# A change to a kernel

A Trainium2 kernel in raw Bass. Each change is traced through the code before it is run; then its result is given, and at the end why.

## The inputs

From the reference program:

~~~python
kernel_name = 'mk_xattn_ffn_d2_seqx_r4_407cd9'
~~~

The reference program's inputs, by name, type and shape:

~~~text
x: float32 [2, 1024, 256]
ctx_1024: float32 [2, 77, 256]
L0_xattn_w_q: float32 [256, 256]
L0_xattn_w_kv: float32 [256, 32]
L0_xattn_w_concat: float32 [256, 256]
L0_ffn_router_w: float32 [8, 256]
L0_ffn_gate_w: float32 [8, 1024, 256]
L0_ffn_up_w: float32 [8, 1024, 256]
L0_ffn_down_w: float32 [8, 256, 1024]
L1_xattn_Wq: float32 [256, 256]
L1_xattn_bq: float32 [256]
L1_xattn_Wk: float32 [256, 256]
L1_xattn_bk: float32 [256]
L1_xattn_Wv: float32 [256, 256]
L1_xattn_bv: float32 [256]
L1_ffn_gate_w: float32 [8, 256]
L1_ffn_w1: float32 [8, 256, 256]
L1_ffn_w2: float32 [8, 256, 256]
L1_ffn_w3: float32 [8, 256, 256]
L1_ffn_w1s: float32 [1, 256, 256]
L1_ffn_w2s: float32 [1, 256, 256]
L1_ffn_w3s: float32 [1, 256, 256]
~~~

## The kernel

This version passes the check below. Parts that the changes do not touch are left out, as marked.

~~~python
import numpy as np
import concourse.bass as bass
from concourse import mybir
from contextlib import ExitStack
P = 128
D = 256
KC = D // P
BATCH, SEQ, NKEY = 2, 1024, 77
NT = BATCH * SEQ // P
GT = 4
NG = NT // GT
GW = GT * P
# ... lines 13 to 22 left out
FIRST = [sum(BLOCKS_OF[:u]) for u in range(NU + 1)]
NBLK = FIRST[NU]
UNIT = [u for u in range(NU) for _ in range(BLOCKS_OF[u])]
LAG = 3
SG = FIRST[HG]
# ... lines 28 to 30 left out
FT = 256
# ... lines 32 to 34 left out
SPAN = (2, 2, 1, 2, 2, 1, 2, 1) * 3
T0 = len(SPAN)
# ... lines 37 to 39 left out
SLOT = [SPAN[:t].count(2) if SPAN[t] == 2 else PAIRS + SPAN[:t].count(1) for t in range(T0)]
# ... lines 41 to 46 left out
WB = 1024
# ... lines 48 to 63 left out
def build_program(nc, A):
# ... lines 65 to 68 left out
    with ctx:
# ... lines 70 to 84 left out
        tile_b = sb("tile_b", [P, 2, T0, E - 1])
# ... lines 86 to 104 left out
        lgT = sb("lgT", [E, GW])
# ... lines 106 to 110 left out
        tb_hi = sb("tb_hi", [P, NG, KC, GW], f32r)
        def norm_set(n, x, t_hi, t_lo):
            d = {k: sb(f"{k}_{n}", shape) for k, shape in (("st", [P, GT, 6]), ("mv", [P, GT, 2]), ("rs", [P, GT]))}
            d.update(x=x, t_hi=t_hi, t_lo=t_lo)
            d.update({k: sem(f"n{n}_{k}") for k in ("var", "rstd", "xn", "mm", "hi", "lo")})
            return d
        na = norm_set("a", sb("x_a", [P, GT, D]), sb("t_hi_a", [P, KC, GW], f32r), sb("t_lo_a", [P, KC, GW], f32r))
        nb = norm_set("b", xnb[:, 0:GT, :], tb_hi[:, 0, :, :], tb_hi[:, 1, :, :])
# ... lines 119 to 141 left out
        cmp_s = sb("cmp_s", [P, 2, T0, E - 1])
        eid_b = sb("eid_b", [P, 2, T0])
# ... lines 144 to 168 left out
        wq_hi, wq_lo = sb("wq_hi", [P, KC, D], f32r, a0), sb("wq_lo", [P, KC, D], f32r, a0)
        wraw2 = xnb[0:UK, GT + 4 * KC:GT + 4 * KC + HG, :]
        wc_hi, wc_lo = sb("wc_hi", [UK, HG, D], f32r, a0), sb("wc_lo", [UK, HG, D], f32r, a0)
        q_hi, q_lo = sb("q_hi", [UM, HG, GW], f32r, a0), sb("q_lo", [UM, HG, GW], f32r, a0)
        p32 = sb("p32", [P, 3, GW], f32, a0)
        p_hi, p_lo = sb("p_hi", [P, 4, GW], f32r, a0), sb("p_lo", [P, 4, GW], f32r, a0)
        top_t = sb("top_t", [P, 2, GT, HU], f32, a0)
        den = sb("den", [HU, 2, GW], f32, a0)
        rec = sb("rec", [P, 2, GT, HU], f32, a0)
        wide = sb("wide", [P, 2, GT, UK], f32, a0)
        rb = sb("rb", [UK, 2, GW], f32, a0)
        a32 = sb("a32", [UK, 2, GW], f32, a0)
        k_hi, k_lo = sb("k_hi", [UM, BATCH, UW], f32r, a0), sb("k_lo", [UM, BATCH, UW], f32r, a0)
        v_hi, v_lo = sb("v_hi", [P, BATCH, NW, UM], f32r, a0), sb("v_lo", [P, BATCH, NW, UM], f32r, a0)
        a_hi = sb("a_hi", [UK, 2, HG, GW], f32r, a0)
# ... lines 184 to 190 left out
        a_lo = sb("a_lo", [UK, 2, HG, GW], f32r, a0)
# ... lines 192 to 198 left out
        xr = sb("xr", [P, 2, 2, D])
        xe_hi, xe_lo = sb("xe_hi", [P, 2, KC, FT], f32r), sb("xe_lo", [P, 2, KC, FT], f32r)
# ... lines 201 to 208 left out
        sT = sb("sT", [NKEY, GW], f32, t1)
# ... lines 210 to 212 left out
        w_hi, w_lo = sb("w_hi", [P, NB0, WB], f32r), sb("w_lo", [P, NB0, WB], f32r)
        def shared_weights(w):
            return w[:, G0:NB0, :].rearrange("p b n -> p (b n)")[:, 0:3 * KC * D].rearrange("p (w c n) -> p w c n", w=3, c=KC)
        ws_hi, ws_lo = shared_weights(w_hi), shared_weights(w_lo)
        ohb = [w[:, 0:G0, :].rearrange("p b n -> p (b n)").rearrange("p (c t q) -> p c t q", c=2, t=NT) for w in (w_lo, w_hi)]
# ... lines 218 to 229 left out
        ps = ctx.enter_context(nc.psum_tensor("ps", [P, 8, 512], f32))
# ... lines 231 to 243 left out
        def route_sems(n):
            return {k: sem(f"r{n}_{k}") for k in ("sub", "exp", "msk", "mm", "hot", "inv", "eid", "tab")}
# ... lines 246 to 253 left out
        def ffn_sems(n):
            d = {k: sem(f"f{n}_{k}") for k in ("w_hi", "w_lo", "xt_mm", "xt_hi", "xt_lo", "gu_mm",
                                               "silu", "h_mul", "h_hi", "h_lo", "d_mm", "y_ok")}
            d.update({k: [sem(f"f{n}_{k}{p}") for p in range(2)] for k in ("x_in", "y_st")})
            return d
        f0, f1 = ffn_sems(0), ffn_sems(1)
# ... lines 260 to 264 left out
        def mm(out, w, x, start, stop):
            return nc.tensor.matmul(out, w, x, start=start, stop=stop, skip_group_check=True)
# ... lines 267 to 284 left out
        def rows(t, g):
            return t[ds(g * GW, GW), :].rearrange("(t p) d -> p t d", p=P)
# ... lines 287 to 337 left out
        for t in range(T0):
            after, on = t > 0 and SPAN[t - 1] == 1, t + 1 < T0
# ... lines 340 to 346 left out
        def halves(t, half=None):
            return sum(SPAN[:t]) + (SPAN[t] if half is None else half + 1)
# ... lines 349 to 355 left out
        def _(sp):
# ... lines 357 to 390 left out
            sp.wait_ge(f0["w_lo"], NB0 * T0)
# ... lines 392 to 395 left out
            for p in range(2):
                sp.wait_ge(f0["y_st"][p], moved(T0 - 2 + p))
# ... lines 398 to 427 left out
        def _(pool):
# ... lines 429 to 483 left out
            g.iota(tile_b[:, 1, PAIRS:T0, :], pattern=[[-1, SINGLES], [0, E - 1]], base=SINGLES - 1, channel_multiplier=0, **io)
            g.iota(tile_b[:, 0, 0:PAIRS, :], pattern=[[2, PAIRS], [0, E - 1]], base=0, channel_multiplier=0, **io)
            link(g.iota(tile_b[:, 0, PAIRS:T0, :], pattern=[[1, SINGLES], [0, E - 1]], base=2 * PAIRS, channel_multiplier=0, **io))
# ... lines 487 to 504 left out
            for b in range(SG * (NG + 2)):
                gr, st = divmod(b, SG)
# ... lines 507 to 545 left out
            for t in range(T0):
                if t + 2 < T0:
# ... lines 548 to 550 left out
                pool.wait_ge(f0["y_ok"], halves(t))
# ... lines 552 to 588 left out
            for t in range(ST):
# ... lines 590 to 592 left out
                pool.wait_ge(f1["y_ok"], 2 * t + 2)
# ... lines 594 to 597 left out
        def _(act):
# ... lines 599 to 606 left out
            copy(wq_hi[:, :, :], wraw[:, :, :]).then_inc(ws0_hi, 1)
# ... lines 608 to 653 left out
            for b in range(SG * (NG + 2)):
                g, st = divmod(b, SG)
# ... lines 656 to 710 left out
            def w0_hi(t, b):
                act.wait_ge(w_in[b], 16 * (t + 1))
                copy(w_hi[:, b, :], wr[:, b, :]).then_inc(f0["w_hi"], 1)
            def x_hi(f, t, p=0):
                act.wait_ge(f["xt_mm"], t + 1)
                copy(xe_hi[:, p, :, :].rearrange("p c n -> p (c n)"), ps[:, 6 + p, :]).then_inc(f["xt_hi"], 1)
            def x_hi0(t):
                n = SPAN[t] * P
                act.wait_ge(f0["xt_mm"], t + 1)
                copy(xe_hi[:, t % 2, :, 0:n], ps[:, 6 + t % 2, 0:KC * n].rearrange("p (c n) -> p c n", c=KC)
                     ).then_inc(f0["xt_hi"], 1)
            def y0(t):
# ... lines 723 to 726 left out
                for half in range(SPAN[t]):
                    act.wait_ge(f0["d_mm"], halves(t, half))
                    s.activation(ye[:, t % 2, half, :], ps[:, 4 + half, 0:D], ACT.Copy,
                                 scale=mw_t[:, SLOT[t]:SLOT[t] + 1]).then_inc(f0["y_ok"], 1)
            def pair0(t):
                after, more = t > 0 and SPAN[t - 1] == 1, t + 1 < T0
# ... lines 733 to 758 left out
            def single0(t):
                on = t + 1 < T0
# ... lines 761 to 781 left out
            for t in range(T0):
                (single0, pair0)[SPAN[t] - 1](t)
            y0(T0 - 1)
# ... lines 785 to 819 left out
            def normed_hi(g):
                for c in range(KC):
                    act.wait_ge(nb["mm"], KC * (NG + g) + c + 1)
                    copy(tb_hi[:, g, c, :], ps[:, 6 + c, :]).then_inc(nb["hi"], 1)
# ... lines 824 to 886 left out
            def w1_hi(i, p, b):
                act.wait_ge(w_in[2 * p + b], 16 * (T0 + i + 1))
                n = WB if b == 0 else WB // 2
                copy(w_hi[:, 2 * p + b, 0:n], wr[:, 2 * p + b, 0:n]).then_inc((f1["w_hi"], wd_hi)[b], 1)
            def y1(i, p, first=False):
# ... lines 892 to 894 left out
                for half in range(2):
                    act.wait_ge(f1["d_mm"], 2 * t + half + 1)
                    copy(ye[:, p, half, :], ps[:, 4 + half, 0:D]).then_inc(f1["y_ok"], 1)
# ... lines 898 to 932 left out
        def _(dve):
# ... lines 934 to 981 left out
            sub(wq_lo[:, :, :], wraw[:, :, :], wq_hi[:, :, :]).then_inc(ws0_lo, 1)
# ... lines 983 to 1076 left out
            for b in range(SG * (NG + 2)):
                g, st = divmod(b, SG)
# ... lines 1079 to 1159 left out
            def place(n, r):
# ... lines 1161 to 1215 left out
                if n == 0:
                    link(v.tensor_tensor(cmp_s[:, :, :, :], tile_b[:, :, :, :],
                                         cum_b[:, :, 0:E - 1].rearrange("p k (o e) -> p k o e", o=1
                                                                        ).to_broadcast([P, 2, T0, E - 1]), ALU.is_ge))
                    link(v.tensor_reduce(eid_b[:, :, :], cmp_s[:, :, :, :], AX.X, ALU.add))
                    link(v.tensor_tensor(eid_f[:, 0:T0], eid_b[:, 0, :], eid_b[:, 1, :], ALU.min))
# ... lines 1222 to 1260 left out
            def w0_lo(t, b):
                dve.wait_ge(f0["w_hi"], parted(t, b))
                sub(w_lo[:, b, :], wr[:, b, :], w_hi[:, b, :]).then_inc(f0["w_lo"], 1)
            def x_lo(f, t, p=0):
                dve.wait_ge(f["xt_hi"], t + 1)
                sub(xe_lo[:, p, :, :].rearrange("p c n -> p (c n)"), ps[:, 6 + p, :],
                    xe_hi[:, p, :, :].rearrange("p c n -> p (c n)")).then_inc(f["xt_lo"], 1)
            def x_lo0(t):
                n = SPAN[t] * P
                dve.wait_ge(f0["xt_hi"], t + 1)
                sub(xe_lo[:, t % 2, :, 0:n], ps[:, 6 + t % 2, 0:KC * n].rearrange("p (c n) -> p c n", c=KC),
                    xe_hi[:, t % 2, :, 0:n]).then_inc(f0["xt_lo"], 1)
# ... lines 1273 to 1303 left out
            def single0(t):
                on = t + 1 < T0
# ... lines 1306 to 1325 left out
            for t in range(T0):
# ... lines 1327 to 1379 left out
            def normed_lo(g):
                for c in range(KC):
                    dve.wait_ge(nb["hi"], KC * (NG + g) + c + 1)
                    sub(tb_lo[g][:, c, :], ps[:, 6 + c, :], tb_hi[:, g, c, :]).then_inc(nb["lo"], 1)
# ... lines 1384 to 1454 left out
            def w1_lo(t, p, b):
                dve.wait_ge((f1["w_hi"], wd_hi)[b], t + 1)
                n = WB if b == 0 else WB // 2
                sub(w_lo[:, 2 * p + b, 0:n], wr[:, 2 * p + b, 0:n], w_hi[:, 2 * p + b, 0:n]
# ... lines 1459 to 1497 left out
        def _(pe):
# ... lines 1499 to 1504 left out
                    ins.then_inc(n["mm"], 1)
            def w3(wh, wl, xh, xl, cols_w, cols_x):
                return [(wh[:, c, cols_w], wl[:, c, cols_w], xh[:, c, cols_x], xl[:, c, cols_x]) for c in range(KC)]
            pe.wait_ge(c_in, 32)
            pe.wait_ge(wk_ok, 1)
            for c in range(KC):
                ins = mm(ps[0:UK, 0, 0:BATCH * NKEY], wk_rep[:, c, :], ctxT[:, c, :], c == 0, c == KC - 1)
            ins.then_inc(k_mm, 1)
            def block_rows():
                pe.wait_ge(ctx_ok, 1)
                for b in range(BATCH):
                    for j in range(NW):
                        at, w = (b * NW + j) * DH, min(P, UW - P * j)
                        for c in range(KC):
                            ins = mm(ps[0:w, 1, at:at + DH], ctx_rep[:, c, b, P * j:P * j + w], wkv[:, c, DH:2 * DH],
                                     c == 0, c == KC - 1)
                ins.then_inc(v_mm, 1)
            pe.wait_ge(ident_ok, 1)
            def layer1_rows():
                pe.wait_ge(l1_in, 96)
                for e in range(KC):
                    for c in range(KC):
                        ins = mm(ps[:, 0, e * D:e * D + BATCH * NKEY], w1k[:, c, e * P:(e + 1) * P], ctxT[:, c, :],
                                 c == 0, c == KC - 1)
                ins.then_inc(kp_mm, 1)
            def layer1_values():
                for b in range(BATCH):
                    out = ps[0:NKEY, 1, b * D:(b + 1) * D]
                    mm(out, ones[0:1, 0:NKEY], bv[:, :], True, False)
                    for c in range(KC):
                        ins = mm(out, ctxT[:, c, b * NKEY:(b + 1) * NKEY], w1v[:, c, :], False, c == KC - 1)
                ins.then_inc(v1_mm, 1)
            def layer1_keys():
                for b in range(BATCH):
                    for e in range(KC):
                        mm(ps[0:NKEY, 0, BATCH * NKEY + b:BATCH * NKEY + b + 1], kpT[:, e, b * NKEY:(b + 1) * NKEY], bq[:, e:e + 1],
                           e == 0, e == KC - 1)
                for c in range(KC):
                    for e in range(KC):
                        ins = mm(ps[:, 0, c * D:c * D + BATCH * NKEY], w1qT[:, e, c * P:(c + 1) * P], kpT[:, e, :], e == 0, e == KC - 1)
                    ins.then_inc(g_mm, 1)
            def turn_rows(g):
                pe.wait_ge(na["xn"], g + 1)
                for c in range(KC):
                    bank_free(pe, "x", KC * g + c + 1)
                    for j in range(GT):
                        ins = T.transpose(ps[:, bank_of("x", KC * g + c + 1), j * P:(j + 1) * P],
                                          na["x"][:, j, c * P:(c + 1) * P], ident[:, :])
                    ins.then_inc(na["mm"], 1)
            def queries(u):
                t, k, c0_ = na, HEADS_OF[u] * DH, (u % HG) * UK
                pe.wait_ge(na["lo"], KC * (u // HG + 1))
                bank_free(pe, "q", u + 1)
                mm3(ps[0:k, bank_of("q", u + 1), :],
                    w3(wq_hi, wq_lo, t["t_hi"], t["t_lo"], slice(c0_, c0_ + k), slice(0, GW))).then_inc(q_mm, 1)
            def rough_scores(u, j):
                k, n = HEADS_OF[u] * DH, HEADS_OF[u] * NKEY
                pe.wait_ge(q_hs, u + 1)
                bank_free(pe, "m", GT * u + j + 1)
                mm(ps[:, bank_of("m", GT * u + j + 1), 0:n], q_hi[0:k, u % HG, j * P:(j + 1) * P],
                   k_hi[0:k, batch_of(u // HG), 0:n], True, True).then_inc(mx_mm, 1)
            def turn_max(u):
                h = HEADS_OF[u]
                pe.wait_ge(mx_ok, GT * (u + 1))
                bank_free(pe, "t", u + 1)
                for j in range(GT):
                    ins = T.transpose(ps[0:h, bank_of("t", u + 1), j * P:(j + 1) * P], top_t[:, u % 2, j, 0:h], ident[:, :])
                ins.then_inc(mt_mm, 1)
            def turn_sums(u):
                h = HEADS_OF[u]
                pe.wait_ge(dn_ok, u + 1)
                bank_free(pe, "d", u + 1)
                for j in range(GT):
                    ins = T.transpose(ps[:, bank_of("d", u + 1), j * h:(j + 1) * h], den[0:h, u % 2, j * P:(j + 1) * P],
                                      ident[0:h, 0:h])
                ins.then_inc(dt_mm, 1)
            def spread(u):
                h = HEADS_OF[u]
                pe.wait_ge(wd_ok, u + 1)
                for j in range(GT):
# ... lines 1585 to 1590 stand in the diff
                    bank_free(pe, "y", KC * g + c + 1)
                    for j in range(GT):
                        ins = T.transpose(ps[:, bank_of("y", KC * g + c + 1), j * P:(j + 1) * P],
                                          nb["x"][:, j, c * P:(c + 1) * P], ident[:, :])
                    ins.then_inc(nb["mm"], 1)
            def concat(g, half):
                if g == 0 and half == 0:
                    pe.wait_ge(ws0_lo, 2)
                pe.wait_ge(a_ls, HG * (g + 1))
                bank_free(pe, "c", 2 * g + half + 1)
                for j in range(2):
                    out = ps[:, bank_of("c", 2 * g + half + 1), j * D:(j + 1) * D]
                    for hg in range(HG):
                        k, at = HEADS_OF[hg] * DH, slice((2 * half + j) * P, (2 * half + j + 1) * P)
                        mm(out, a_hi[0:k, g % 2, hg, at], wc_hi[0:k, hg, :], hg == 0, False)
                        mm(out, a_hi[0:k, g % 2, hg, at], wc_lo[0:k, hg, :], False, False)
                        ins = mm(out, a_lo[0:k, g % 2, hg, at], wc_hi[0:k, hg, :], False, hg == HG - 1)
                ins.then_inc(cc_mm, 1)
            def scores(b):
                u = UNIT[b]
                j = b - FIRST[u]
                w, bt = width(u, j), batch_of(u // HG)
                if b >= 2:
                    pe.wait_ge(p_ex, b - 1)
                if j == 0:
                    pe.wait_ge(q_ls, u + 1)
                    pe.wait_ge(mt_ok, u + 1)
                out, cols = ps[0:w, b % 2, :], slice(P * j, P * j + w)
                mm(out, k_hi[:, bt, cols], q_hi[:, u % HG, :], True, False)
                mm(out, k_lo[:, bt, cols], q_hi[:, u % HG, :], False, False)
                mm(out, k_hi[:, bt, cols], q_lo[:, u % HG, :], False, True).then_inc(s_mm, 1)
            def values(b):
                u = UNIT[b]
                j = b - FIRST[u]
                w, bt = width(u, j), batch_of(u // HG)
                pe.wait_ge(p_ls, b + 1)
                if j == 0 and u >= 2:
                    pe.wait_ge(a_ok, u - 1)
                out, last = ps[0:UM, 3 + u % 2, :], b == FIRST[u + 1] - 1
                mm(out, v_hi[0:w, bt, j, :], p_hi[0:w, b % 4, :], j == 0, False)
                mm(out, v_lo[0:w, bt, j, :], p_hi[0:w, b % 4, :], False, False)
                mm(out, v_hi[0:w, bt, j, :], p_lo[0:w, b % 4, :], False, last).then_inc(pv_mm, 1)
            turn_rows(0)
            block_rows()
            pe.wait_ge(ws0_lo, 1)
            queries(0)
            pe.wait_ge(kv_hi, 1)
            for j in range(GT):
                rough_scores(0, j)
            queries(1)
            turn_max(0)
            for j in range(GT):
                rough_scores(1, j)
            pe.wait_ge(kv_lo, 1)
            def logits(L, n, k, bank_):
                if L == 0:
                    bank_free(pe, "l", k + 1)
                pe.wait_ge(n["lo"], KC * (k + 1))
                mm3(ps[0:E, bank_, :], [(rw_hi[:, L, c, :], rw_lo[:, L, c, :], n["t_hi"][:, c, :], n["t_lo"][:, c, :])
                                        for c in range(KC)]).then_inc(lt_mm, 1)
            def logits_back(L, g, bank_):
                pe.wait_ge(lt_cp, L * NG + g + 1)
                alone(pe)
                for j in range(GT):
                    ins = T.transpose(ps[:, bank_, j * E:(j + 1) * E], lgT[:, j * P:(j + 1) * P], ident[0:E, 0:E])
                ins.then_inc(lg_mm, 1)
            for b in range(SG * (NG + 2)):
                g, st = divmod(b, SG)
                if b < NBLK:
                    scores(b)
                if LAG <= b < NBLK + LAG:
                    values(b - LAG)
                if b == NBLK + LAG:
                    pe.wait_ge(p_ex, NBLK)
                    layer1_rows()
                if b == NBLK + LAG + 1:
                    layer1_values()
                if b == NBLK + LAG + 2:
                    pe.wait_ge(kp_sb, KC)
                    layer1_keys()
                if st == 0 and 1 <= g <= NG:
                    turn_sums(HG * g - 2)
                if st == 1 and g < NG:
                    turn_max(HG * g + 1)
                    queries(HG * g + 2)
                if st == 1 and 1 <= g <= NG:
                    spread(HG * g - 2)
                if st in (2, 3) and g < NG:
                    for j in (0, 1):
                        rough_scores(HG * g + 2, 2 * (st - 2) + j)
                if st == 2 and g + 1 < NG:
                    turn_rows(g + 1)
                if st == 3 and 1 <= g <= NG:
                    turn_sums(HG * g - 1)
                if st == 4 and 1 <= g <= NG:
                    spread(HG * g - 1)
                if st == 4 and g >= 2:
                    turn_normed(g - 2)
                if st == 5 and g < NG:
                    turn_max(HG * g + 2)
                if st == 5 and g + 1 < NG:
                    queries(HG * g + 3)
                if st in (6, 7) and g + 1 < NG:
                    for j in (0, 1):
                        rough_scores(HG * g + 3, 2 * (st - 6) + j)
                if st == 6 and g >= 2:
                    logits(0, nb, g - 2, bank_of("l", g - 1))
                if st == 7 and g < NG:
                    turn_sums(HG * g)
                if st == 7 and g >= 2:
                    logits_back(0, g - 2, bank_of("l", g - 1))
                if st == 8 and g + 1 < NG:
                    queries(HG * g + 4)
                if st == 8 and g < NG:
                    spread(HG * g)
                if st == 9 and g + 1 < NG:
                    turn_max(HG * g + 3)
                if st in (9, 10) and g + 1 < NG:
                    for j in (0, 1):
# ... lines 1710 to 1715 stand in the diff
                mm(ps[:, b, 0:P], upperb[:, :], m2, True, True)
                mm(ps[:, b, P:2 * P], onesb[:, :], m2, True, True).then_inc(r["mm"], 1)
            def invert(r, n, b, w):
                for t in range(NT):
                    if t % GT == 0:
                        pe.wait_ge(r["hot"], t // GT + 1)
# ... lines 1722 to 1731 stand in the diff
                        ins = T.transpose(ps[:, 6 + p, c * FT + half * P:c * FT + (half + 1) * P],
                                          xr[:, p, half, c * P:(c + 1) * P], ident[:, :])
                ins.then_inc(f["xt_mm"], 1)
            def transpose0(t):
                pe.wait_ge(f0["x_in"][t % 2], moved(t))
                n = SPAN[t] * P
                for c in range(KC):
                    for half in range(SPAN[t]):
                        ins = T.transpose(ps[:, 6 + t % 2, c * n + half * P:c * n + (half + 1) * P],
                                          xr[:, t % 2, half, c * P:(c + 1) * P], ident[:, :])
                ins.then_inc(f0["xt_mm"], 1)
            def gate_up(wb, bg, bu, p):
                for which, bk_ in ((0, bg), (1, bu)):
                    for j in range(2):
                        cols = [slice(c * 512 + which * 256 + j * P, c * 512 + which * 256 + (j + 1) * P) for c in range(KC)]
                        ins = mm3(ps[:, bk_, j * FT:(j + 1) * FT],
                                  [(w_hi[:, wb, cols[c]], w_lo[:, wb, cols[c]], xe_hi[:, p, c, :], xe_lo[:, p, c, :])
                                   for c in range(KC)])
                return ins
            def down(k, half, wb, start, stop, row=None):
                q, j = k // 2 if row is None else row, k % 2
                out, hs = ps[:, 4 + half, 0:D], slice(half * P, (half + 1) * P)
                ws = slice((k % 4) * D, (k % 4 + 1) * D)
                mm(out, h_hi[:, q, j, hs], w_hi[:, wb, ws], start, False)
                mm(out, h_hi[:, q, j, hs], w_lo[:, wb, ws], False, False)
                return mm(out, h_lo[:, q, j, hs], w_hi[:, wb, ws], False, stop)
            def gate_up0(t, q):
                pe.wait_ge(f0["xt_lo"], t + 1)
                pe.wait_ge(f0["w_lo"], parted(t, q))
                if t and (q < 2 or SPAN[t] == 1):
                    pe.wait_ge(f0["h_mul"], G0 * (t - 1) + ((2, 4) if SPAN[t - 1] == 1 else (3, 4) if SPAN[t] == 2 else (3, 3, 4, 4))[q])
                if SPAN[t] == 2:
                    if q >= 2:
                        pe.wait_ge(f0["h_mul"], G0 * t + q - 1)
                    ins = gate_up(q, q % 2, 2 + q % 2, t % 2)
                else:
                    cols = [slice(c * 512, (c + 1) * 512) for c in range(KC)]
                    ins = mm3x(ps[:, (0, 2, 1, 3)[q], :],
                               [(xe_hi[:, t % 2, c, 0:P], xe_lo[:, t % 2, c, 0:P], w_hi[:, q, cols[c]], w_lo[:, q, cols[c]])
                                for c in range(KC)])
                ins.then_inc(f0["gu_mm"], 1)
            def turn_h(t, k):
                pe.wait_ge(f0["h_mul"], G0 * t + 2 * k + 2)
                if k == 0:
                    pe.wait_ge(f0["y_ok"], halves(t - 1))
                for j in range(GT):
                    ins = T.transpose(ps[:, (5, 6 + t % 2)[k], j * P:(j + 1) * P], hf[:, k, j * P:(j + 1) * P], ident[:, :])
                ins.then_inc(ht_mm, 1)
            def down_single(t, part):
                pe.wait_ge(f0["w_lo"], parted(t, G0 + part))
                pe.wait_ge(f0["h_lo"], parts_of(t, part))
                for k in range(GT * part, GT * (part + 1)):
                    hs, ws = slice((k % GT) * P, (k % GT + 1) * P), slice((k % GT) * D, (k % GT + 1) * D)
                    hh, hl = (h[:, part, :, :].rearrange("p c n -> p (c n)")[:, hs] for h in (h_hi, h_lo))
                    mm(ps[:, 4, 0:D], hh, w_hi[:, G0 + part, ws], k == 0, False)
                    mm(ps[:, 4, 0:D], hh, w_lo[:, G0 + part, ws], False, False)
                    ins = mm(ps[:, 4, 0:D], hl, w_hi[:, G0 + part, ws], False, k == 7)
                if part:
                    ins.then_inc(f0["d_mm"], 1)
            def pair0(t):
                for q in range(G0):
                    gate_up0(t, q)
                    if q == 0 and t and SPAN[t - 1] == 1:
                        down_single(t - 1, 1)
                transpose0(t + 1)
                if t:
                    pe.wait_ge(f0["y_ok"], halves(t - 1))
                for part in (range(0, 6), range(6, 8)):
                    for half in range(2):
                        for k in part:
                            pe.wait_ge(f0["w_lo"], parted(t, G0 + k // 4))
                            pe.wait_ge(f0["h_lo"], parts_of(t, k // 2))
                            ins = down(k, half, G0 + k // 4, k == 0, k == 7)
                        if k == 7:
                            ins.then_inc(f0["d_mm"], 1)
            def single0(t):
                for q in range(3):
                    gate_up0(t, q)
                turn_h(t, 0)
                gate_up0(t, 3)
                if t + 1 < T0:
                    transpose0(t + 1)
                down_single(t, 0)
                turn_h(t, 1)
            transpose0(0)
            for t in range(T0):
                (single0, pair0)[SPAN[t] - 1](t)
            down_single(T0 - 1, 1)
            pe.wait_ge(wss_lo, 1)
            pe.wait_ge(vg_lo, 2 + KC)
            def turn_centred(g):
                b = 3 * (g % 2)
                if g >= 2:
                    pe.wait_ge(x3_ok, GT * (g - 1))
                transpose_group(na, NG + g, b)
            def scores1(g):
                bt = batch_of(g)
                pe.wait_ge(na["lo"], KC * (NG + g + 1))
                mm3(ps[0:KP, 3 * (g % 2) + 2, :], [(g_hi[:, c, bt, :], g_lo[:, c, bt, :], na["t_hi"][:, c, :], na["t_lo"][:, c, :])
                                                   for c in range(KC)]).then_inc(st_mm, 1)
            def scores_back(g):
                pe.wait_ge(st_cp, g + 1)
                for j in range(GT):
                    ins = T.transpose(ps[:, 3 * (g % 2), j * KP:j * KP + NKEY], sT[:, j * P:(j + 1) * P], ident[0:NKEY, 0:NKEY])
                ins.then_inc(l_mm, 1)
            def turn_weights(g):
                pe.wait_ge(l_exp, GT * (g + 1))
                for j in range(GT):
                    ins = T.transpose(ps[0:NKEY, 3 * (g % 2) + 2, j * P:(j + 1) * P], p1[:, g % 2, j, 0:NKEY], ident[:, :])
                ins.then_inc(p1_mm, 1)
            def values1(g):
                bt = batch_of(g)
                pe.wait_ge(p1_ls, g + 1)
                for j in range(GT):
                    out = ps[:, 3 * (g % 2) + j // 2, (j % 2) * D:(j % 2 + 1) * D]
                    vh, vl = vp_hi[:, bt, :], vp_lo[:, bt, :]
                    mm(out, pt1_hi[:, j, :], vh, True, False)
                    mm(out, pt1_hi[:, j, :], vl, False, False)
                    mm(out, pt1_lo[:, j, :], vh, False, True).then_inc(o1_mm, 1)
            def turn_normed1(g):
                pe.wait_ge(nb["xn"], NG + g + 1)
                if g >= 1:
                    pe.wait_ge(lg_ok, NG + g)
                for c in range(KC):
                    for j in range(GT):
                        ins = T.transpose(ps[:, 6 + c, j * P:(j + 1) * P], xnb[:, g * GT + j, c * P:(c + 1) * P], ident[:, :])
                    ins.then_inc(nb["mm"], 1)
            def logits1(g):
                pe.wait_ge(nb["lo"], KC * (NG + g + 1))
                mm3(ps[0:E, 6, :], [(rw_hi[:, 1, c, :], rw_lo[:, 1, c, :], tb_hi[:, g, c, :], tb_lo[g][:, c, :])
                                    for c in range(KC)]).then_inc(lt_mm, 1)
            def shared(g, i):
                if g == 0:
                    pe.wait_ge(x3_ok, GT * NG)
                else:
                    pe.wait_ge(shf_ok, KC * (g - 1) + i + 1)
                for which in range(2):
                    ins = mm3(ps[:, 2 * i + which, :],
                              [(ws_hi[:, which, k, i * P:(i + 1) * P], ws_lo[:, which, k, i * P:(i + 1) * P],
                                tb_hi[:, g, k, :], tb_lo[g][:, k, :]) for k in range(KC)])
                ins.then_inc(sgu_mm, 1)
            def shared_down(g, h):
                pe.wait_ge(sh_lo, KC * (g + 1))
                if g >= 1:
                    pe.wait_ge(so_ok, 2 * (g - 1) + h + 1)
                for j in (2 * h, 2 * h + 1):
                    ins = mm3(ps[:, 4 + h, (j % 2) * D:(j % 2 + 1) * D],
# ... lines 1879 to 1891 stand in the diff
            values1(1)
            scores1(2)
            turn_centred(3)
            scores_back(2)
            turn_normed1(0)
            scores1(3)
            turn_weights(2)
            logits1(0)
            scores_back(3)
            values1(2)
            logits_back(1, 0, 7)
            turn_weights(3)
            turn_normed1(1)
            values1(3)
            logits1(1)
            logits_back(1, 1, 7)
            shared(0, 0)
            turn_normed1(2)
            shared(0, 1)
            logits1(2)
            logits_back(1, 2, 7)
            turn_normed1(3)
            shared_down(0, 0)
            logits1(3)
            logits_back(1, 3, 7)
            shared(1, 0)
            shared_down(0, 1)
            count(r1, 7)
            shared(1, 1)
            shared(2, 0)
            shared(2, 1)
            invert(r1, 1, 6, COLS[1])
            shared_down(1, 0)
            shared_down(1, 1)
            shared(3, 0)
            shared(3, 1)
            shared_down(2, 0)
            shared_down(2, 1)
            def transpose1(t, p):
                pe.wait_ge(f1["x_in"][p], 32 * (t // 2 + 1) if isinstance(t, int) else 16 * t + 32 - 16 * p)
                transpose_x(f1, p)
            def down1(t, p, first=False):
                pe.wait_ge(f1["h_lo"], t + 1)
                pe.wait_ge(wd_lo, t + 1)
                if not first:
                    pe.wait_ge(f1["y_ok"], 2 * t)
                for half in range(2):
                    for k in range(2):
                        ins = down(k, half, 2 * p + 1, k == 0, k == 1, row=p)
                    ins.then_inc(f1["d_mm"], 1)
            def tile1(t, p, start=False, more=True):
                pe.wait_ge(f1["xt_lo"], t + 1)
                pe.wait_ge(f1["w_lo"], t + 1)
                if not start:
                    pe.wait_ge(f1["h_mul"], t - 1)
                gate_up(2 * p, 2 * p, 2 * p + 1, p).then_inc(f1["gu_mm"], 1)
                if more:
                    transpose1(t + 2, p)
            transpose1(0, 0)
            transpose1(1, 1)
            pe.wait_ge(shf_ok, KC * NG)
            tile1(0, 0, start=True)
            shared_down(3, 0)
            tile1(1, 1, start=True)
            shared_down(3, 1)
            pe.wait_ge(so_ok, 2 * NG)
            down1(0, 0, first=True)
            with pe.Fori(1, (ST - 3) // 2) as i:
                tile1(2 * i, 0)
                down1(2 * i - 1, 1)
                tile1(2 * i + 1, 1)
                down1(2 * i, 0)
            tile1(ST - 3, 0)
            down1(ST - 4, 1)
            tile1(ST - 2, 1, more=False)
            down1(ST - 3, 0)
            tile1(ST - 1, 0, more=False)
            down1(ST - 2, 1)
            down1(ST - 1, 0)
def kernel(**inputs):
# ... lines 1972 to 2011 left out
~~~

## The check

Each version is built for the chip and then run in the instruction-level simulator with its race detector on. The run must end, and the outputs must be finite and agree with the reference within bounds. A version can fail by a data race, a semaphore race, a deadlock, NaN or inf, wrong values, a read of memory that it has not written, or a refusal by the build. The simulator fills memory that was never written with NaN and refuses most reads of bytes that still belong to an earlier tile. The race detector takes semaphore waits and drains, with what follows from them, as order. Queue order serves between TensorE's matmuls and transposes, except in the row-tile case below; on another engine it does not order a compute instruction's write after an earlier compute instruction's read, whatever the distance. It also counts as data races, when nothing orders them, two engines on one PSUM bank and 32-partition quadrant, reads included; two matmuls from different row tiles of one tiling mode into one bank and quadrant; and two Pool instructions in which different Q7 cores both read or both write the same 16 partitions, the cores being counted from each operand's start partition. A wait on an engine's compute instruction covers its earlier compute instructions. Most reads of SBUF or PSUM bytes last written under another tensor's name are refused, padding included.

## Change 1, to the kernel above

~~~diff
--- before.py
+++ after.py
@@ -1585,6 +1585,12 @@
                     ins = mm(ps[0:h * DH, bank_of("d", u + 1), j * P:(j + 1) * P], wide[:, u % 2, j, 0:h * DH], ident[:, :],
                              True, True)
                 ins.then_inc(bc_mm, 1)
+            def idle_products(k):
+                for _ in range(k):
+                    mm(ps[:, 4, :], wq_hi[:, 0, 0:P], wq_hi[:, 0:2, :].rearrange("p c d -> p (c d)"), True, True)
+            def idle_products1(k):
+                for _ in range(k):
+                    mm(ps[:, 5, :], w_hi[:, 0, 0:P], w_hi[:, 0, 0:GW], True, True)
             def turn_normed(g):
                 pe.wait_ge(nb["xn"], g + 1)
                 for c in range(KC):
@@ -1710,6 +1716,12 @@
                         rough_scores(HG * g + 4, 2 * (st - 9) + j)
                 if st in (9, 10) and 1 <= g <= NG:
                     concat(g - 1, st - 9)
+                if b == SG * NG + 10:
+                    idle_products(20)
+                if b == SG * (NG + 1) + 4:
+                    idle_products(4)
+                if b == SG * (NG + 1) + 6:
+                    idle_products(2)
             def count(r, b):
                 pe.wait_ge(r["msk"], 2)
                 m2 = msk[:, :, :].rearrange("p t e -> p (t e)")
@@ -1722,10 +1734,13 @@
                     for c in range(2):
                         ins = mm(ps[:, b, 0:w], ohb[n][:, c, t, :], oha[:, c, t, 0:w], t == 0 and c == 0, t == NT - 1 and c == 1)
                 ins.then_inc(r["inv"], 1)
+            idle_products(14)
             count(r0, 0)
+            idle_products(36)
             invert(r0, 0, 2, COLS[0])
             pe.wait_ge(ws_ok, 1)
             mm(ps[:, 7, 0:E], ones[:, :], wsum[:, :], True, True).then_inc(ws_mm, 1)
+            idle_products(28)
             def transpose_x(f, p):
                 for c in range(KC):
                     for half in range(2):
@@ -1879,13 +1894,18 @@
                               [(hs_hi[:, c, j * P:(j + 1) * P], hs_lo[:, c, j * P:(j + 1) * P],
                                 ws_hi[:, 2, c, :], ws_lo[:, 2, c, :]) for c in range(KC)])
                 ins.then_inc(sd_mm, 1)
+            pe.wait_ge(f0["y_ok"], halves(T0 - 1, 0))
+            idle_products1(76)
             turn_centred(0)
+            idle_products1(6)
             scores1(0)
             turn_centred(1)
             scores_back(0)
+            idle_products1(9)
             scores1(1)
             turn_weights(0)
             scores_back(1)
+            idle_products1(4)
             values1(0)
             turn_weights(1)
             turn_centred(2)
~~~

### Trace

1. The hunks, in order.
 - 1585: defines `idle_products(k)` (writes `ps[:, 4, :]`, reads `wq_hi`) and `idle_products1(k)` (writes `ps[:, 5, :]`, reads `w_hi[:, 0, ...]`). Neither has an increment.
 - 1710: adds 20, 4 and 2 calls in the attention loop at three values of `b`, bank 4.
 - 1722: adds 14 before `count(r0, 0)`, 36 before `invert`, 28 after the `ws_mm` matmul, bank 4.
 - 1879: adds a PE wait on `f0["y_ok"]`, then 76, 6, 9 and 4 products in bank 5 around the first layer-1 groups.

2. Operand legality. The stationary operand `wq_hi[:, 0, 0:P]` is 128 partitions by 128 columns. The moving operand `wq_hi[:, 0:2, :]` has KC = 2 and D = 256, so it merges to 512 contiguous columns. The output is [128, 512] fp32 = 2048 bytes, one bank. `w_hi[:, 0, 0:GW]` is 512 of WB = 1024 columns. Both pairs are f32r throughout. K = 128 keeps one full row tile. The shapes are legal, and each call has start and stop True.

3. Is `wq_hi` written before the first read? ACT does `copy(wq_hi...)...then_inc(ws0_hi, 1)`, DVE follows with the `wq_lo` subtraction and `ws0_lo`, and PE did `pe.wait_ge(ws0_lo, 1)` before `queries(0)`. The first idle product comes much later on PE. DVE read `wq_hi` to make `wq_lo`, which implies a completed ACT copy.

4. Loop positions. The schedule runs `st` up to 10, consistent with SG = 11. NG = 2048/128/4 = 4, so NBLK = 44 and the loop runs b = 0..65. The last `values` is at b = 46. The idle calls fall at b = 54, 59 and 61.

5. Who owns bank 4 in the loop? `values` writes `3 + u % 2`; the last unit, 11, uses bank 4, and its result is evacuated with `a_ok`. Could that read overlap the products at b = 54? `concat(3, 0)` at b = 53 executes `pe.wait_ge(a_ls, HG * (g + 1))` = 12 first. `a_ls` marks the low part of unit 11's normalised values, which derive from the bank-4 evacuation. Its producer lines are left out, but by the data flow bank 4 has been read by then.

6. Do rotating banks include 4 at that stage? `bank_of` is left out. The fixed users include `scores` on 0 and 1 and `values` on 3 and 4, with `values` guarded by its own `a_ok` wait rather than `bank_free`. That fits rotations outside 3 and 4 while values run. Whether a late key such as "c", "y" or "l" gets bank 4 is not visible, so nothing printed shows a conflict.

7. After the loop. `count(r0, 0)` uses bank 0, `invert(r0, 0, 2, ...)` bank 2, and the `ws_mm` matmul bank 7. `transpose0(0)` uses bank 6. The first FFN use of bank 4 is `down` of tile 0, whose k = 0 matmul has start True. That clears the bits over the bank and overwrites; the Trainium skill states that matmuls start and complete in program order on TensorE. Leftover idle data therefore reaches no sum.

8. Do the bytes of `wq_hi` survive to the last 28 products? `wq_hi` is allocated in stack `a0`, while `xr`, `xe_hi`, `w_hi` and `w_lo` are allocated later. If `a0` is closed before `xr` and allocation restarts at its base, the 4096 bytes of `xr` would cover the 2048 of `wq_hi`. The tile-0 gather waits on the routing table, which follows `r["inv"]` and not these 28 products, so that would be a race. The lines between `a_lo` and `xr` (192-198), and those before `wq_hi`, are left out. The printed code fixes neither the close nor the address. Tensors first written behind PE work, such as `xe_hi` after `xt_mm`, would be harmless there. This stays open and is the main risk.

9. The new wait. SPAN sums to 13 per eight entries, 39 in all. `halves(T0 - 1, 0)` = 38 + 0 + 1 = 39. `y0` increments once per half: 39 in total, reached on the last tile. ACT's last increment needs `d_mm`, which PE gives in `down_single(T0 - 1, 1)` before this wait. No cycle forms, and only ACT is seen incrementing `y_ok`.

10. Bank 5 before the 76 products. The tile-22 pair's half 1 sat there, and `y_ok` covers its read. `turn_h(23, 0)` then wrote bank 5; its readers make `h_hi` and `h_lo`, and `down_single(23, 0)` waits for `f0["h_lo"]`. The bank is free.

11. Bank 5 in layer 1. `turn_centred(0)` takes 0 and 1, `scores1(0)` bank 2, and `turn_centred(1)` 3 and 4. The 6 and 9 products precede `scores1(1)`, the first bank-5 user (3 + 2 = 5). Do the last 4 destroy `scores1(1)` or meet its reader? `scores_back(1)` first waits `st_cp >= 2`, the copy of bank 5 into `sT`. The 4 come after it, and `turn_weights(1)` rewrites bank 5 later on PE. Closed by `pe.wait_ge(st_cp, g + 1)`.

12. `w_hi` block 0 as a source. Tile 23 wrote it, and `gate_up0(23, 0)` waited on `w_lo`. The shared weights lie in blocks G0 onward, so they do not touch block 0. `ohb[1]` aliases block 0, but the layer-1 one-hots need logits that PE computes after the idle products. `w1_hi` needs the layer-1 routing. Each later write therefore descends from later PE instructions.

13. Weighing. The bank-5 section closes on printed lines, the wait is reachable, and no result consumes idle output. The riskiest new access is the read of `wq_hi` beside the tile-0 gather; if it fails, a data race comes first, ahead of a stale-name read. The printed lines establish no overlap. For bank 4, the line that closes the risk is `pe.wait_ge(a_ls, HG * (g + 1))`. The forecast is a pass with moderate confidence.

Verdict before the run: it passes the check (chance of passing: 63 in 100).

### Result

The version failed with a data race.

~~~text
RaceCondition: Single-core race (core 0)
WRITE(xr) without proper synchronization with prior op READ(wq_hi) which is PE instruction #942, but this WRITE is only synchronized with PE instructions through #922. The current op is SDMA packets on SWDGE queue 0 (qPoolDynamic) engines 0,1,2,3,4,5,6,7,8,9,10,11,12,13,14,15 (#0 on engine 0).
Prior Instruction I-7602 :  PE Matmult out=[dt.float32@ps_set+2048:[[4096, 128], [1, 512]]] in=[dt.float32r@wq_hi_set:[[512, 128], [1, 512]], dt.float32r@wq_hi_set:[[512, 128], [1, 128]]] start_tensor_calc=True stop_tensor_calc=True tile_size=(128, 128) tile_position=(0, 0) 
Current Instruction I-1915 :  PL DMACopy out=[dt.float32@xr_set:[[1024, 128], [1, 256]]] in=[dt.float32@xn_d_set:[[256, 2048], [1, 256]], dt.int32@gat0_set:[[46, 128], [1, 1]], R[Pool_last_index_1913]] queue=qPoolDynamic mode=Copy oob_is_err=True cce_op=AluOpType.bypass single_packet=False ant_dge_precooked=False  update:S[f0_x_in0]+=16
~~~

## Trying a fix

Step 8 left this open: the tile-0 gather writes `xr` over `wq_hi`, ordered through PE #922 only, while #942 likely belongs to `idle_products(28)`. These products need a source that stays live; `upperb`, already read by `count(r0, 0)` and needed again by `count(r1, 7)`, is one.

~~~diff
--- before.py
+++ after.py
@@ -1741,5 +1741,6 @@
             pe.wait_ge(ws_ok, 1)
             mm(ps[:, 7, 0:E], ones[:, :], wsum[:, :], True, True).then_inc(ws_mm, 1)
-            idle_products(28)
+            for j in range(28 * GT):
+                mm(ps[:, 4, (j % GT) * P:(j % GT + 1) * P], upperb[:, :], upperb[:, :], True, True)
             def transpose_x(f, p):
                 for c in range(KC):
~~~

The last products no longer touch `wq_hi`; the 14 and 36 remaining ones precede the `r0` inverse on PE, on which the gather likely depends. Four 128-column products replace each 512-column one, still in bank 4. `upperb` is multiplied by itself, so its left-out dtype matches. The residual risk is a later fault in the bank-5 section, for example a left-out writer of `w_hi` block 0, which this race hid. Chance of passing: 83 in 100.

The patched version failed with a data race.

~~~text
RaceCondition: Single-core race (core 0)
READ(w_hi) without proper synchronization with prior op WRITE(pt1_hi) which is Activation instruction #569, but this READ is only synchronized with Activation instructions through #568.
Prior Instruction I-4038 : ACT Activation wait:S[p1_mm]>=1 out=[dt.float32r@pt1_hi_set:[[512, 77], [1, 512]]] in=[dt.float32@ps_set+1024:[[4096, 77], [1, 512]], 0, 1, 0] func=ActivationFunctionType.Copy  update:S[p1_hs]++1
Current Instruction I-11446 :  PE Matmult out=[dt.float32@ps_set+2560:[[4096, 128], [1, 512]]] in=[dt.float32r@w_hi_set:[[6144, 128], [1, 512]], dt.float32r@w_hi_set:[[6144, 128], [1, 128]]] start_tensor_calc=True stop_tensor_calc=True tile_size=(128, 128) tile_position=(0, 0) 
~~~

### A second try, on top of the first

The first fault is gone: `xr` no longer appears, and one that it hid shows, which step 12 missed. The message has a PE matmul into bank 5 (`ps_set+2560`) reading `w_hi` where ACT #569 wrote `pt1_hi`; PE is ordered only through #568. That ACT copy waits for `p1_mm` of 1, given by `turn_weights(0)`. The 76, 6 and 9 products precede that call on PE, so the reader is one of `idle_products1(4)`, two calls later. `pt1_hi` therefore reuses bytes of `w_hi` block 0. A wait on `p1_hs` would only turn the race into a read under another tensor's name. These four need a source still live: `upperb`, which ran cleanly before layer 1 and is needed until `count(r1, 7)`.

~~~diff
--- before.py
+++ after.py
@@ -1907,5 +1907,6 @@
             turn_weights(0)
             scores_back(1)
-            idle_products1(4)
+            for j in range(4 * GT):
+                mm(ps[:, 5, (j % GT) * P:(j % GT + 1) * P], upperb[:, :], upperb[:, :], True, True)
             values1(0)
             turn_weights(1)
~~~

After `turn_weights(0)` no idle product reads `w_hi`. The earlier 76, 6 and 9 precede the `p1_mm` increment that releases the `pt1_hi` write. Bank 5 is still free at the four, since `scores_back(1)` waits for `st_cp` of 2, and `turn_weights(1)` overwrites it later on PE. What remains is a later fault not yet reached, such as a left-out user of bank 5; that weighs little. Chance of passing: 88 in 100.

The patched version passed the check.

The run confirms both replacements in the simulator; the patched version was not run on a chip. The patch cures the faults without added order: the last 28 and 4 products no longer read the bytes that `xr` and `pt1_hi` take over. It gives up their 512-column form for 112 and 16 products of 128 columns on `upperb`. That `upperb` stays intact was inferred across left-out lines, and the pass bears it out. The second edit was not run alone.

## Why change 1 failed

The check requires a write to be ordered after an earlier read of the same bytes; queue order on PE serves another engine only for the instructions up to one that its waits reach. Before the change, the routing descended from the printed PE readers of `wq_hi`, in `queries`.

The second fault falls under the converse rule: a read needs order after an earlier write, and most reads of bytes last written under another tensor's name are refused. Before the change, the last printed `w_hi` block 0 read of that phase, in `gate_up0`, preceded `turn_weights(0)`.

On a chip the overlap is real, but only dead products read the changed bytes. The first `down` matmul of tile 0 has start True and overwrites bank 4, so by the code no result changes: only the checker objects.

The trace in hindsight. Step 8 found the exact pair and rightly said that the gather follows `r["inv"]` and "not these 28 products". Step 13 then turned the open question into a pass: "The printed lines establish no overlap."

The printed code pointed the other way. `wq_hi` carries the extra argument `a0`, as do other attention buffers, while `xr`, `xe_hi` and `w_hi` follow without it. A separate stack for attention tensors suggests reuse once attention ends. The 28 products carry no increment, and the next PE work, `transpose0(0)`, itself waits for the gather.

Step 12 claims that each later write of `w_hi` block 0 "descends from later PE instructions". It weighed `ohb[1]` and `w1_hi`, but not a tensor under another name. The first try's run refuted it: the write of `pt1_hi` descends from `turn_weights(0)`, which stands before the last four products. Step 13's "The bank-5 section closes on printed lines" falls with it, though the bank itself was free, as step 11 says. The counts in steps 4, 5 and 9 hold.

To carry over. When filler instructions read a buffer after the phase that used it, treat later tensors, under whatever name or allocation scope, as possible occupants of its bytes. Look for an increment on a compute instruction of the filler's engine at or after the last filler read, or on a drain after it, that the writers of such a tensor wait on, directly or through a chain of waits.
